# A change to a kernel

A Trainium2 kernel in Tile for eight cores. Each change is traced through the code before it is run; then its result is given, and at the end why.

## The inputs

From the reference program:

~~~python
kernel_name = 'mk_prb_d2_jaxref_r8_1374e3'
~~~

The reference program's inputs, by name, type and shape, before any split over the cores:

~~~text
L0_attn_x: bfloat16 [32, 256, 128]
L0_attn_W_qkv: bfloat16 [128, 384]
L0_attn_W_out: bfloat16 [128, 128]
L0_ffn_router_w: bfloat16 [64, 128]
L0_ffn_e_bias: bfloat16 [64]
L0_ffn_Wg: bfloat16 [64, 128, 64]
L0_ffn_Wu: bfloat16 [64, 128, 64]
L0_ffn_Wd: bfloat16 [64, 64, 128]
L0_ffn_SWg: bfloat16 [128, 128]
L0_ffn_SWu: bfloat16 [128, 128]
L0_ffn_SWd: bfloat16 [128, 128]
L1_attn_Wq: bfloat16 [128, 128]
L1_attn_bq: bfloat16 [128]
L1_attn_Wk: bfloat16 [128, 128]
L1_attn_bk: bfloat16 [128]
L1_attn_Wv: bfloat16 [128, 128]
L1_attn_bv: bfloat16 [128]
L1_attn_Wm1: bfloat16 [256, 128]
L1_attn_bm1: bfloat16 [128]
L1_attn_Wm2: bfloat16 [128, 128]
L1_attn_bm2: bfloat16 [128]
L1_attn_Wo: bfloat16 [256, 128]
L1_attn_bo: bfloat16 [128]
L1_ffn_gate_w: bfloat16 [8, 128]
L1_ffn_w1: bfloat16 [8, 256, 128]
L1_ffn_w2: bfloat16 [8, 128, 256]
L1_ffn_w3: bfloat16 [8, 256, 128]
~~~

## The kernel

This version passes the check below.

~~~python
import numpy as np
import ml_dtypes
import concourse.bass as bass
import concourse.tile as tile
from concourse import mybir
BF = mybir.dt.bfloat16
HF = mybir.dt.float16
I32 = mybir.dt.int32
U16 = mybir.dt.uint16
F32 = mybir.dt.float32
ACT = mybir.ActivationFunctionType
ALU = mybir.AluOpType
AX = mybir.AxisListType
def input_shard_spec():
    eight = (("core_a", "core_b", "hbm"), None, None)
    return {"L0_attn_x": eight, "L0_ffn_Wg": eight, "L0_ffn_Wu": eight, "L0_ffn_Wd": eight,
            "L1_ffn_w1": eight, "L1_ffn_w2": eight, "L1_ffn_w3": eight}
def _constants():
    P = np.arange(128)
    ident = np.eye(128, dtype=np.float32)
    blk = (P[:, None] // 8 == P[None, :] // 8).astype(np.float32)
    M2 = np.arange(256)
    caus = np.concatenate([np.where(M2[None, :] > 2 * P[:, None] + a, -1e30, 0.0) for a in range(2)], 1).astype(np.float32)
    inv = (1.0 / 500000.0 ** (np.arange(0, 8, 2, dtype=np.float32) / 8)).astype(np.float32)
    t = np.arange(256, dtype=np.float32)
    fr = t[:, None] * inv[None, :]
    emb = np.concatenate([fr, fr], -1)
    cos, sin = np.cos(emb), np.sin(emb)
    sc = 8.0 ** -0.5
    order = np.concatenate([2 * P, 2 * P + 1])
    cosq = np.tile(cos[order].T, (16, 1)) * sc
    sinq = np.tile(sin[order].T, (16, 1)) * sc
    ctk = cos.reshape(128, 16)
    stk = sin.reshape(128, 16)
    blkc = (P[:, None] // 8 == np.arange(16)[None, :]).astype(np.float32)
    cat = np.concatenate([ident, blk, blkc, cosq, sinq, ctk, stk], 1).astype(np.float16)
    E = np.arange(64)
    same = (E[:, None] % 2 == E[None, :] % 2).astype(np.float32)
    lower = same * (E[None, :] < E[:, None])
    rows = E[None, :].repeat(64, 0)
    cols = np.stack([32.0 * E, 64.0 * (E // 2), E % 2], 1)
    sort = np.concatenate([same, lower, cols, rows], 1).astype(np.float16)
    return np.concatenate([ident, caus], 1).astype(ml_dtypes.bfloat16), cat, sort
def kernel(tc, ins, outs):
    nc = tc.nc
    V, S, G, T, SY = nc.vector, nc.scalar, nc.gpsimd, nc.tensor, nc.sync
    out = outs[0]
    cb_np, ch_np, cs_np = _constants()
    constb = nc.inline_tensor(cb_np, name="kconstb")
    consth = nc.inline_tensor(ch_np, name="kconsth")
    consts_ = nc.inline_tensor(cs_np, name="kconsts")
    NCONST = ch_np.shape[1]
    coef_dr = nc.dram_tensor("coef_dr", [2, 64, 512], HF)
    gate_dr = nc.dram_tensor("gate_dr", [8, 1024], HF)
    ET = mybir.EngineType
    MAIN = 20
    CH = 4
    with (
        tc.tile_pool(name="w", bufs=1) as wp,
        tc.tile_pool(name="a", bufs=1) as ap_,
        tc.tile_pool(name="r", bufs=2) as rp,
        tc.tile_pool(name="r4", bufs=6) as r4,
        tc.tile_pool(name="cbp", bufs=7) as cbp,
        tc.tile_pool(name="pmp", bufs=1) as pmp,
        tc.tile_pool(name="bp", bufs=3) as bp,
        tc.tile_pool(name="ps", bufs=6, space=bass.MemoryType.PSUM) as pp,
        tc.tile_pool(name="pa", bufs=1, space=bass.MemoryType.PSUM) as pa,
    ):
        cnt = [0]
        def ps(shape=(128, 512), dt=F32):
            cnt[0] += 1
            return pp.tile(list(shape), dt, tag="ps", name=f"ps{cnt[0]}")
        def st(pool, shape, dt=HF, name=None, tag=None):
            cnt[0] += 1
            kw = {"tag": tag} if tag else {}
            return pool.tile(list(shape), dt, name=name or f"t{cnt[0]}", **kw)
        S.preload_act_table_set("natural_log_exp_and_others")
        x_sb = st(wp, [128, 8, 128], BF, name="x_sb")
        xr = ins["L0_attn_x"][:, :, :].rearrange("b (p h) d -> p b (h d)", p=128)
        cbf = st(wp, [128, 640], BF, name="cbf")
        rw_sb = st(wp, [64, 128], BF, name="rw_sb")
        eb_sb = st(wp, [128, 64], BF, name="eb_sb")
        ebc = st(wp, [64, 1], BF, name="ebc")
        csr = st(wp, [64, cs_np.shape[1]], name="csr")
        wqkv = st(wp, [128, 384], BF, name="wqkv")
        cst = st(wp, [128, NCONST], name="cst")
        SY.dma_start(out=x_sb[:, 0:4, :].rearrange("p (b h) d -> p b (h d)", b=2), in_=xr[:, 0:2, :])
        S.dma_start(out=ebc[:], in_=ins["L0_ffn_e_bias"][:].unsqueeze(1))
        SY.dma_start(out=rw_sb[:], in_=ins["L0_ffn_router_w"][:, :])
        S.dma_start(out=cbf[:, 0:128], in_=constb[:, 0:128])
        SY.dma_start(out=eb_sb[:], in_=ins["L0_ffn_e_bias"][:].unsqueeze(0).to_broadcast([128, 64]))
        S.dma_start(out=csr[:], in_=consts_[:, :])
        SY.dma_start(out=x_sb[:, 4:8, :].rearrange("p (b h) d -> p b (h d)", b=2), in_=xr[:, 2:4, :])
        swg, swu, swd = (st(wp, [128, 128], BF, name=n) for n in ("swg", "swu", "swd"))
        wout = st(wp, [128, 128], BF, name="wout")
        wg, wu = (st(bp, [128, 64, 64], BF, tag="big", name=n) for n in ("wg", "wu"))
        wd = st(bp, [128, 32, 128], BF, tag="big", name="wd")
        wsh = [st(wp, [128, 512], BF, name=f"wsh{k}") for k in range(3)]
        bcol = st(wp, [128, 4], BF, name="bcol")
        bo_sb = st(wp, [1, 128], BF, name="bo_sb")
        gw_sb = st(wp, [8, 128], BF, name="gw_sb")
        sq = {}
        for n in ("Wq", "Wk", "Wv", "Wm2"):
            sq[n] = st(wp, [128, 128], BF, name=n)
        for n in ("Wm1", "Wo"):
            sq[n] = st(wp, [128, 2, 128], BF, name=n)
        def mid_loads():
            SY.dma_start(out=swg[:], in_=ins["L0_ffn_SWg"][:, :])
            SY.dma_start(out=swu[:], in_=ins["L0_ffn_SWu"][:, :])
            SY.dma_start(out=swd[:], in_=ins["L0_ffn_SWd"][:, :])
            SY.dma_start(out=wout[:], in_=ins["L0_attn_W_out"][:, :])
        def late_loads():
            SY.dma_start(out=cbf[:, 128:640], in_=constb[:, 128:640])
            SY.dma_start(out=gw_sb[:], in_=ins["L1_ffn_gate_w"][:, :])
            for n in ("Wq", "Wk", "Wv", "Wm2"):
                SY.dma_start(out=sq[n][:], in_=ins["L1_attn_" + n][:, :])
            for n in ("Wm1", "Wo"):
                SY.dma_start(out=sq[n][:], in_=ins["L1_attn_" + n][:, :].rearrange("(a p) d -> p a d", p=128))
            for j, n in enumerate(("bq", "bv", "bm1", "bm2")):
                SY.dma_start(out=bcol[:, j:j + 1], in_=ins["L1_attn_" + n][:].unsqueeze(1))
            SY.dma_start(out=bo_sb[:], in_=ins["L1_attn_bo"][:].unsqueeze(0))
        l1raw = st(wp, [128, 3, 256], BF, name="l1raw")
        l1sh = st(wp, [128, 768], BF, name="l1sh")
        l1w = st(wp, [128, 8, 768], BF, name="l1w")
        def l1_loads():
            for k, n in enumerate(("w1", "w3")):
                SY.dma_start(out=l1raw[:, k, :], in_=ins["L1_ffn_" + n][0, :, :].rearrange("(p a) d -> p (a d)", a=2))
            SY.dma_start(out=l1raw[:, 2, :], in_=ins["L1_ffn_w2"][0, :, :])
        def l1_transpose():
            p = ps((128, 6, 128), BF)
            for q in range(6):
                k, aa = q // 2, q % 2
                T.transpose(p[:, q, :], l1raw[:, k, 128 * aa:128 * aa + 128] if k < 2 else l1raw[:, 2, aa::2], ident)
            S.copy(l1sh[:], p[:].rearrange("p q f -> p (q f)"))
        def l1_gather():
            with tc.collective(replica_groups=[list(range(8))], shared_outs=[l1w[:]], sems=1) as cc:
                (recv,) = cc.sems
                cc.remote_dma_broadcast_einops(l1w[:], l1sh[:], remote_sem=recv, repeat="R p f -> S p R f")
                cc.wait_inc(recv, 16, acquire=[l1w[:]])
        def l1_w(e, k, aa):
            return l1w[:, e, 256 * k + 128 * aa:256 * k + 128 * aa + 128]
        ident = cbf[:, 0:128]
        caus = cbf[:, 128:640]
        idh = cst[:, 0:128]
        blkc = cst[:, 128:272]
        cosq = cst[:, 272:528]
        sinq = cst[:, 528:784]
        ctk = cst[:, 784:800].rearrange("p (a j) -> p a j", a=2)
        stk = cst[:, 800:816].rearrange("p (a j) -> p a j", a=2)
        same, lower = csr[:, 0:64], csr[:, 64:128]
        ecol, dcol, parc = csr[:, 128:129], csr[:, 129:130], csr[:, 130:131]
        iota64 = csr[:, 131:195]
        def load_shards():
            for k, n in enumerate(("Wg", "Wu")):
                SY.dma_start(out=wsh[k][:].rearrange("p (e i) -> p e i", e=8), in_=ins["L0_ffn_" + n][:, :, :].rearrange("e h i -> h e i"))
            SY.dma_start(out=wsh[2][:].rearrange("p (s h) -> p s h", s=4), in_=ins["L0_ffn_Wd"][:, :, :].rearrange("(s b) i h -> (b i) s h", b=2))
            SY.dma_start(out=cst[:], in_=consth[:, :])
            SY.dma_start(out=wqkv[:], in_=ins["L0_attn_W_qkv"][:, :])
        def gather_weights(k):
            full = (wg, wu, wd)[k][:].rearrange("p a b -> p (a b)").rearrange("p (r f) -> p r f", r=8)
            with tc.collective(replica_groups=[list(range(8))], shared_outs=[full], sems=1) as cc:
                (recv,) = cc.sems
                cc.remote_dma_broadcast_einops(full, wsh[k][:], remote_sem=recv, repeat="R p f -> S p R f")
                cc.wait_inc(recv, 16, acquire=[full])
        load_shards()
        for k in range(3):
            gather_weights(k)
        accs = [pa.tile([128, 4, 128], F32, name=f"acc{z}") for z in range(2)]
        zrow = st(wp, [1, 640], BF, name="zrow")
        G.memset(zrow[:], 0.0)
        ones1 = st(wp, [1, 128], name="ones1")
        G.memset(ones1[:], 1.0)
        onec = st(wp, [128, 1], name="onec")
        G.memset(onec[:], 1.0)
        epsc = st(wp, [128, 4], F32, name="epsc")
        G.memset(epsc[:, 2:3], -1e-6)
        G.memset(epsc[:, 3:4], 1e-6)
        G.memset(epsc[:, 0:1], 1e-5)
        G.memset(epsc[:, 1:2], -1.0)
        def accmm(i, lhsT, rhs):
            T.matmul(accs[i // 4][:, i % 4, :], lhsT, rhs, start=False, stop=True, skip_group_check=True)
        for hb in range(2):
            T.matmul(accs[hb][:], zrow[:, 512:640], zrow[:, 0:512], start=True, stop=True, skip_group_check=True)
        rst = st(ap_, [64, 6], F32, name="rst")
        rmv = st(ap_, [64, 2], F32, name="rmv")
        V.bn_stats(rst[:], rw_sb[:])
        V.bn_aggr(rmv[:], rst[:])
        rwh, rwl = st(ap_, [64, 128], BF, name="rwh"), st(ap_, [64, 128], BF, name="rwl")
        V.tensor_scalar(rwh[:], rw_sb[:], rmv[:, 0:1], None, ALU.subtract)
        V.scalar_tensor_tensor(rwl[:], rw_sb[:], rmv[:, 0:1], rwh[:], ALU.subtract, ALU.subtract)
        p = ps((128, 2, 64), BF)
        T.transpose(p[:, 0, :], rwh[:], ident[0:64, 0:64])
        T.transpose(p[:, 1, :], rwl[:], ident[0:64, 0:64])
        rwT = st(ap_, [128, 2, 64], BF, name="rwT")
        S.copy(rwT[:], p[:])
        stt = st(ap_, [128, 8, 6], F32, name="bst")
        mv = st(ap_, [128, 8, 2], F32, name="mv")
        rstd = st(ap_, [128, 8], F32, name="rstd")
        lnv = st(ap_, [128, 8], F32, name="lnv")
        nmr = st(ap_, [128, 8], F32, name="nmr")
        nrs = st(ap_, [128, 8], F32, name="nrs")
        xn = st(ap_, [128, 8, 128], name="xn")
        xT = st(ap_, [128, 8, 128], BF, name="xT")
        xnT = st(ap_, [128, 1024], name="xnT")
        for hb in range(2):
            i4 = slice(4 * hb, 4 * hb + 4)
            p = ps((128, 4, 128), BF)
            for i in range(4 * hb, 4 * hb + 4):
                T.transpose(p[:, i - 4 * hb, :], x_sb[:, i, :], ident)
            S.copy(xT[:, i4, :], p[:])
        plog = ps((128, 8, 64))
        def ln0a(hb):
            i4 = slice(4 * hb, 4 * hb + 4)
            R4 = range(4 * hb, 4 * hb + 4)
            for i in R4:
                V.bn_stats(stt[:, i, :], x_sb[:, i, :])
            for i in R4:
                V.bn_aggr(mv[:, i, :], stt[:, i:i + 1, :])
            S.activation(lnv[:, i4], mv[:, i4, 1], ACT.Ln, bias=epsc[:, 0:1])
            S.activation(rstd[:, i4], lnv[:, i4], ACT.Exp, scale=-0.5)
            V.tensor_scalar(nrs[:, i4], rstd[:, i4], -1.0, None, ALU.mult)
            for i in R4:
                for j in range(2):
                    T.matmul(plog[:, i, :], xT[:, i, :], rwT[:, j, :], start=(j == 0), stop=(j == 1))
        def ln0b(hb, act):
            i4 = slice(4 * hb, 4 * hb + 4)
            R4 = range(4 * hb, 4 * hb + 4)
            V.tensor_tensor(nmr[:, i4], nrs[:, i4], mv[:, i4, 0], ALU.mult)
            for i in R4:
                if i % 4 < act:
                    S.activation(xn[:, i, :], x_sb[:, i, :], ACT.Identity, bias=nmr[:, i:i + 1], scale=rstd[:, i:i + 1])
                else:
                    V.tensor_scalar(xn[:, i, :], x_sb[:, i, :], mv[:, i, 0:1], rstd[:, i:i + 1], ALU.subtract, ALU.mult)
            p = ps((128, 4, 128), HF)
            for i in R4:
                T.transpose(p[:, i - 4 * hb, :], xn[:, i, :], idh)
            S.copy(xnT[:, 512 * hb:512 * hb + 512], p[:].rearrange("p a b -> p (a b)"))
        perm = idx = rrow = None
        def rank_experts():
            nonlocal perm, idx, rrow
            ebf = st(wp, [64, 1], F32, name="ebf")
            V.tensor_copy(ebf[:], ebc[:])
            parf = st(wp, [64, 1], F32, name="parf")
            V.tensor_copy(parf[:], parc)
            rk = st(wp, [64, 2], F32, name="rk")
            tmpr = st(wp, [64, 2, 64], name="tmpr")
            V.scalar_tensor_tensor(tmpr[:, 0, :], eb_sb[0:64, :], ebf[:], same, ALU.is_gt, ALU.mult, accum_out=rk[:, 0:1])
            V.scalar_tensor_tensor(tmpr[:, 1, :], eb_sb[0:64, :], ebf[:], lower, ALU.is_equal, ALU.mult, accum_out=rk[:, 1:2])
            rank = st(wp, [64, 1], F32, name="rank")
            V.tensor_tensor(rank[:], rk[:, 0:1], rk[:, 1:2], ALU.add)
            slotv = st(wp, [64, 1], F32, name="slotv")
            V.scalar_tensor_tensor(slotv[:], rank[:], 2.0, parf[:], ALU.mult, ALU.add)
            rank1 = st(wp, [64, 1], name="rank1")
            V.tensor_scalar(rank1[:], rank[:], 1.0, None, ALU.add)
            perm = st(wp, [64, 64], name="perm")
            V.tensor_scalar(perm[:], iota64, slotv[:], None, ALU.is_equal)
            yield
            pg_ = st(wp, [64, 4, 8, 16], name="pg_")
            S.copy(pg_[:], perm[:].rearrange("p (c j) -> p c j", c=4).unsqueeze(2).to_broadcast([64, 4, 8, 16]))
            pd_ = st(wp, [64, 2, 2, 4, 16], name="pd_")
            for b in range(2):
                S.copy(pd_[:, :, b, :, :], perm[:].rearrange("p (k s b) -> p k s b", k=2, b=2)[:, :, :, b].unsqueeze(2).to_broadcast([64, 2, 4, 16]))
            pidx = ps((128, 6))
            for c in range(4):
                T.matmul(pidx[:, c:c + 1], pg_[:, c, :, :].rearrange("p g j -> p (g j)"), ecol, start=True, stop=True)
            for c in range(2):
                T.matmul(pidx[:, 4 + c:5 + c], pd_[:, c, :, :, :].rearrange("p b g j -> p (b g j)"), dcol, start=True, stop=True)
            prow = ps((1, 64))
            T.matmul(prow[:], rank1[:], idh[0:64, 0:64], start=True, stop=True)
            yield
            idx = st(wp, [128, 4, 2], U16, name="idx")
            V.tensor_copy(idx[:, 0:2, :].rearrange("p a b -> p (a b)"), pidx[:, 0:4])
            V.tensor_copy(idx[:, 2:4, 0], pidx[:, 4:6])
            V.tensor_scalar(idx[:, 2:4, 1], pidx[:, 4:6], 32.0, None, ALU.add)
            rrow = st(wp, [1, 64], F32, name="rrow")
            V.tensor_copy(rrow[:], prow[:])
            yield
        ws = [[None] * 2 for _ in range(3)]
        def sort_weights(k, q):
            raw = (wg, wu, wd)[k]
            t = st(wp, [128, 32, 64], BF, name=f"ws{k}{q}")
            ws[k][q] = t
            r_ = raw[:].bitcast(F32)
            if k == 2:
                r_ = r_.rearrange("p s (q d) -> p (s q) d", q=2)
            G.indirect_copy(t[:].bitcast(F32), r_, idx[:, (2 if k == 2 else 0) + q, :], True)
        def pair_w(s):
            q, j = s // 16, s % 16
            return (ws[0][q][:, 2 * j:2 * j + 2, :].rearrange("p a b -> p (a b)"),
                    ws[1][q][:, 2 * j:2 * j + 2, :].rearrange("p a b -> p (a b)"),
                    ws[2][q][:].rearrange("p (q s) d -> p s q d", q=2)[:, j, :, :])
        coefs, coefTs, kreg = [], [None, None], [None, None]
        def router(hb):
            i4 = slice(4 * hb, 4 * hb + 4)
            sc = st(rp, [128, 4, 64], F32, tag="sc")
            for j in range(4):
                S.activation(sc[:, j, :], plog[:, 4 * hb + j, :], ACT.Exp, scale=nrs[:, 4 * hb + j:4 * hb + j + 1])
            S.activation(sc[:], sc[:], ACT.Ln, bias=1.0)
            S.activation(sc[:], sc[:], ACT.Exp, scale=-1.0)
            yield
            sfc = st(rp, [128, 4, 64], F32, tag="sfc")
            V.tensor_tensor(sfc[:], sc[:], eb_sb[:].unsqueeze(1).to_broadcast([128, 4, 64]), ALU.add)
            yield
            sv = sfc[:].rearrange("p t (g k) -> p (t g) k", k=8)
            h4, l4 = st(rp, [128, 32, 4], F32, tag="h4"), st(rp, [128, 32, 4], F32, tag="l4")
            V.tensor_tensor(h4[:], sv[:, :, 0:4], sv[:, :, 4:8], ALU.max)
            yield
            V.tensor_tensor(l4[:], sv[:, :, 0:4], sv[:, :, 4:8], ALU.min)
            yield
            h2, l2 = st(rp, [128, 32, 2], F32, tag="rh2"), st(rp, [128, 32, 2], F32, tag="rl2")
            V.tensor_tensor(h2[:], h4[:, :, 0:2], h4[:, :, 2:4], ALU.min)
            yield
            V.tensor_tensor(l2[:], l4[:, :, 0:2], l4[:, :, 2:4], ALU.max)
            yield
            V.tensor_tensor(l2[:], l2[:], h2[:], ALU.max)
            yield
            V.tensor_tensor(h2[:], h4[:, :, 0:2], h4[:, :, 2:4], ALU.max)
            yield
            g1, g2 = st(rp, [128, 32], F32, tag="g1"), st(rp, [128, 32], F32, tag="g2")
            V.tensor_tensor(g1[:], h2[:, :, 0], h2[:, :, 1], ALU.min)
            yield
            V.tensor_tensor(g2[:], l2[:, :, 0], l2[:, :, 1], ALU.max)
            yield
            V.tensor_tensor(g2[:], g2[:], g1[:], ALU.max)
            yield
            V.tensor_tensor(g1[:], h2[:, :, 0], h2[:, :, 1], ALU.max)
            yield
            gs = st(rp, [128, 4, 8], F32, tag="gs")
            V.tensor_tensor(gs[:].rearrange("p t g -> p (t g)"), g1[:], g2[:], ALU.add)
            yield
            gm8 = st(rp, [128, 4, 8], F32, tag="gm8")
            for j in range(4):
                V.max(gm8[:, j, :], gs[:, j, :])
            yield
            gmask = st(rp, [128, 32], F32, tag="gmask")
            V.tensor_tensor(gmask[:].rearrange("p (t g) -> p t g", g=8), gs[:], gm8[:, :, 3:4].to_broadcast([128, 4, 8]), ALU.is_ge)
            yield
            V.tensor_tensor(sv, sv, gmask[:].unsqueeze(2).to_broadcast([128, 32, 8]), ALU.mult)
            yield
            em8 = st(rp, [128, 4, 8], F32, tag="em8")
            rep = st(rp, [128, 4, 64], F32, tag="rep")
            ssum = st(rp, [128, 4], F32, tag="ssum")
            for j in range(4):
                V.max(em8[:, j, :], sfc[:, j, :])
            yield
            for j in range(4):
                V.match_replace(rep[:, j, :], em8[:, j, :], sfc[:, j, :], -1e30)
            yield
            for j in range(4):
                V.scalar_tensor_tensor(sc[:, j, :], rep[:, j, :], -1e29, sc[:, j, :], ALU.is_le, ALU.mult, accum_out=ssum[:, j:j + 1])
            yield
            V.tensor_scalar(ssum[:], ssum[:], 1e-20, 0.4, ALU.add, ALU.mult)
            yield
            V.reciprocal(ssum[:], ssum[:])
            yield
            coef = st(rp, [128, 4, 64], tag="coef")
            V.tensor_tensor(coef[:], sc[:], ssum[:].unsqueeze(2).to_broadcast([128, 4, 64]), ALU.mult)
            yield
            p = ps((64, 4, 128), HF)
            for j in range(4):
                T.transpose(p[:, j, :], coef[:, j, :], idh)
            pk = ps((1, 64))
            for j in range(4):
                T.matmul(pk[:], onec[:], coef[:, j, :], start=(j == 0), stop=(j == 3))
            ct = st(ap_, [64, 512], name=f"coefT{hb}")
            S.copy(ct[:], p[:].rearrange("p a b -> p (a b)"))
            coefTs[hb] = ct
            kv_ = st(rp, [1, 64], F32, tag="kv_")
            V.scalar_tensor_tensor(kv_[:], pk[:], 0.0, rrow[:], ALU.is_gt, ALU.mult)
            km = st(rp, [1, 1], F32, tag="km")
            V.tensor_reduce(km[:], kv_[:], AX.X, ALU.max)
            ki = st(ap_, [1, 1], I32, name=f"ki{hb}")
            V.tensor_copy(ki[:], km[:])
            kreg[hb] = ki
            yield
        cbt = {}
        def cb_view(hb, s):
            return cbt[(hb, s // CH)][:, s % CH, :]
        def cb_load(eng, hb, c0, n, dst):
            for b in range(2):
                src = coef_dr[hb, :, :].rearrange("(s b) t -> b s t", b=2)[b, c0:c0 + n, :].unsqueeze(0).to_broadcast([64, n, 512])
                eng.dma_start(out=dst[64 * b:64 * b + 64, 0:n, :], in_=src)
        def coef_dma(hb):
            p = ps((64, 512))
            T.matmul(p[:], perm[:], coefTs[hb][:], start=True, stop=True)
            cs_ = st(ap_, [64, 512], name=f"coefS{hb}")
            S.copy(cs_[:], p[:])
            SY.dma_start(out=coef_dr[hb, :, :], in_=cs_[:])
        def cb_main(hb, lo, hi):
            for c in range(lo, hi):
                t = cbt[(hb, c)] = st(cbp, [128, CH, 512], tag="cb", name=f"cb{hb}{c}")
                cb_load(SY, hb, CH * c, CH, t)
        wrot = st(ap_, [128, 256], BF, name="wrot")
        a = wrot[:].rearrange("p (h j) -> p h j", j=8)
        bsrc = wqkv[:, 0:256].rearrange("p (h j) -> p h j", j=8)
        G.tensor_scalar(a[:, :, 0:4], bsrc[:, :, 4:8], -1.0, None, ALU.mult)
        G.tensor_copy(a[:, :, 4:8], bsrc[:, :, 0:4])
        kf = st(ap_, [128, 8, 128], name="kf")
        vo = st(ap_, [128, 8, 144], name="vo")
        G.memset(vo[:, :, 128:144], 1.0)
        qf = st(ap_, [128, 1024], name="qf")
        lastexp = [None]
        def feat(fo, u1, u2):
            x0 = st(rp, [128, 512], tag="rx0")
            V.tensor_tensor(x0[:], u1[:], u2[:], ALU.add)
            ex = st(rp, [128, 512], tag="rex")
            lastexp[0] = S.activation(ex[:], x0[:], ACT.Exp)
            x1 = st(rp, [128, 512], tag="rx1")
            V.tensor_scalar(x1[:], x0[:], 1.0, None, ALU.add)
            yield
            V.scalar_tensor_tensor(fo, ex[:], 1.0, x1[:], ALU.min, ALU.max)
        def attn0(hb):
            i4 = slice(4 * hb, 4 * hb + 4)
            pk, pkr, pv = ps((128, 4, 128)), ps((128, 4, 128)), ps((128, 4, 128))
            for j in range(4):
                i = 4 * hb + j
                lt = xnT[:, 128 * i:128 * i + 128]
                T.matmul(pk[:, j, :], lt, wqkv[:, 128:256], start=True, stop=True)
                T.matmul(pkr[:, j, :], lt, wrot[:, 128:256], start=True, stop=True)
                T.matmul(pv[:, j, :], lt, wqkv[:, 256:384], start=True, stop=True)
            S.copy(vo[:, i4, 0:128], pv[:])
            pq, pqr = ps(), ps()
            T.matmul(pq[:], wqkv[:, 0:128], xnT[:, 512 * hb:512 * hb + 512], start=True, stop=True)
            T.matmul(pqr[:], wrot[:, 0:128], xnT[:, 512 * hb:512 * hb + 512], start=True, stop=True)
            yield
            t1, t2 = st(rp, [128, 512], tag="rt1"), st(rp, [128, 512], tag="rt2")
            for tt, pz, tb in ((t1, pk, ctk), (t2, pkr, stk)):
                for b2 in range(2):
                    V.tensor_tensor(
                        tt[:, 256 * b2:256 * b2 + 256].rearrange("p (a h j) -> p a h j", a=2, j=8),
                        pz[:, 2 * b2:2 * b2 + 2, :].rearrange("p a (h j) -> p a h j", j=8),
                        tb.unsqueeze(2).to_broadcast([128, 2, 16, 8]), ALU.mult)
            yield
            fk = feat(kf[:, i4, :].rearrange("p a b -> p (a b)"), t1, t2)
            next(fk)
            t1, t2 = st(rp, [128, 512], tag="rt1"), st(rp, [128, 512], tag="rt2")
            for tt, pz, tb in ((t1, pq, cosq), (t2, pqr, sinq)):
                V.tensor_tensor(tt[:].rearrange("p (b t) -> p b t", b=2), pz[:].rearrange("p (b t) -> p b t", b=2),
                                tb.unsqueeze(1).to_broadcast([128, 2, 256]), ALU.mult)
            yield
            fq = feat(qf[:, 512 * hb:512 * hb + 512], t1, t2)
            next(fq)
            yield
            drain([fk])
            drain([fq])
        def attn0_tail(hb):
            pkv = ps((128, 2, 144))
            for b2 in range(2):
                for j in range(2):
                    i = 4 * hb + 2 * b2 + j
                    T.matmul(pkv[:, b2, :], kf[:, i, :], vo[:, i, :], start=(j == 0), stop=(j == 1))
            kvm = st(rp, [128, 2, 144], tag="kvm")
            V.tensor_tensor(kvm[:], pkv[:], blkc.unsqueeze(1).to_broadcast([128, 2, 144]), ALU.mult)
            yield
            yield
            pn, pd = ps((128, 4, 128)), ps((128, 4, 16))
            for j in range(4):
                qs = qf[:, 512 * hb + 128 * j:512 * hb + 128 * j + 128]
                T.matmul(pd[:, j, :], qs, kvm[:, j // 2, 128:144], start=True, stop=True)
            for j in range(4):
                qs = qf[:, 512 * hb + 128 * j:512 * hb + 128 * j + 128]
                T.matmul(pn[:, j, :], qs, kvm[:, j // 2, 0:128], start=True, stop=True)
            dm = st(rp, [128, 4, 16], F32, tag="dm")
            V.tensor_scalar(dm[:], pd[:], 1e-6, None, ALU.max)
            V.reciprocal(dm[:], dm[:])
            yield
            on = st(rp, [128, 4, 128], tag="on")
            V.tensor_tensor(on[:].rearrange("p a (h j) -> p a h j", j=8), pn[:].rearrange("p a (h j) -> p a h j", j=8),
                            dm[:].unsqueeze(3).to_broadcast([128, 4, 16, 8]), ALU.mult)
            yield
            yield
            p = ps((128, 4, 128), HF)
            for j in range(4):
                T.transpose(p[:, j, :], on[:, j, :], idh)
            onT = st(rp, [128, 4, 128], tag="onT")
            S.copy(onT[:], p[:])
            yield
            yield
            for j in range(4):
                accmm(4 * hb + j, onT[:, j, :], wout[:])
            yield
        mulc = [0]
        lastmm = [None]
        def mul_eng(frac):
            mulc[0] += frac
            if mulc[0] >= 1:
                mulc[0] -= 1
                return G
            return V
        class Unit:
            def __init__(self, w, rhs, base, cbv=None, frac=0.0, nat=False, pre=None):
                self.w, self.rhs, self.base, self.cbv, self.frac, self.nat, self.pre = w, rhs, base, cbv, frac, nat, pre
            def a1(self):
                if self.pre:
                    self.pre()
                lg, lu, self.wd = self.w()
                rg, ru = self.rhs()
                pg, pu = ps(), ps()
                T.matmul(pg[:], lg, rg, start=True, stop=True)
                lastmm[0] = T.matmul(pu[:], lu, ru, start=True, stop=True).ins
                sg = st(rp, [128, 512], tag="sg")
                S.activation(sg[:], pg[:], ACT.Silu)
                self.pu, self.sg = pu, sg
            def a2(self):
                self.h = st(r4, [128, 512], tag="h")
                V.tensor_tensor(self.h[:], self.pu[:], self.sg[:], ALU.mult)
            def a3(self):
                if self.cbv is not None:
                    h2_ = st(r4, [128, 512], tag="h2")
                    mul_eng(self.frac).tensor_tensor(h2_[:], self.h[:], self.cbv(), ALU.mult)
                    self.h = h2_
            def b(self):
                unit_b(self.h, self.wd, self.base, self.nat)
        def unit_b(h, wdn, base, nat=False):
            for j in range(4):
                c0 = 256 * (j // 2) + j % 2
                accmm(base + j, h[:, c0:256 * (j // 2) + 256:2] if nat else h[:, 128 * j:128 * j + 128], wdn)
        def xh(hb):
            return xnT[:, 512 * hb:512 * hb + 512]
        def shared0(hb):
            return Unit(lambda: (swg[:], swu[:], swd[:]), lambda: (xh(hb), xh(hb)), 4 * hb)
        def routed0(hb, s, cbv, frac):
            return Unit(lambda: pair_w(s), lambda: (xh(hb), xh(hb)), 4 * hb, cbv, frac)
        def step(fillers):
            while fillers:
                try:
                    if lastmm[0] is None:
                        next(fillers[0])
                    else:
                        with tc.issue_after(lastmm[0]):
                            next(fillers[0])
                    return
                except StopIteration:
                    fillers.pop(0)
        def drain(fillers):
            while fillers:
                step(fillers)
        def run_units(units, fillers=(), lag=4, rest=True):
            lists = [f if isinstance(f, list) else [f] for f in fillers]
            lastmm[0] = None
            for n in range(len(units) + lag):
                if n < len(units):
                    units[n].a1()
                if 0 <= n - 1 < len(units):
                    units[n - 1].a2()
                if 0 <= n - 2 < len(units):
                    units[n - 2].a3()
                if n >= lag:
                    units[n - lag].b()
                for f in lists:
                    step(f)
            if rest:
                for f in lists:
                    drain(f)
        def chunks(hb):
            n = kreg[hb]
            K = nc.values_load(n[0:1, 0:1], min_val=0, max_val=32, engines=[ET.PE, ET.Activation, ET.DVE, ET.Pool])
            def extra(c0):
                if c0 >= 32:
                    return
                with tc.If(K > c0):
                    cx = st(ap_, [128, CH, 512], name=f"cx{hb}{c0}", tag="cxr")
                    cb_load(G, hb, c0, CH, cx)
                    run_units([routed0(hb, s, (lambda s=s: cx[:, s - c0, :]), 0.4) for s in range(c0, c0 + CH)])
                    extra(c0 + CH)
            extra(MAIN)
        sqT = fold = bqk = bm1f = bh = bl = gwT = None
        def prep_small():
            nonlocal sqT, fold, bqk, bm1f, bh, bl, gwT
            p = ps((128, 4, 128), BF)
            for j, n in enumerate(("Wq", "Wk", "Wv", "Wm2")):
                T.transpose(p[:, j, :], sq[n][:], ident)
            yield
            sqT = st(wp, [128, 4, 128], BF, name="sqT")
            S.copy(sqT[:], p[:])
            p = ps((128, 4, 128))
            T.matmul(p[:, 0, :], sqT[:, 0, :], sqT[:, 1, :], start=True, stop=True)
            T.matmul(p[:, 1, :], sqT[:, 2, :], sq["Wo"][:, 1, :], start=True, stop=True)
            T.matmul(p[:, 2, :], sqT[:, 3, :], sq["Wo"][:, 0, :], start=True, stop=True)
            T.matmul(p[:, 3, 0:1], sqT[:, 1, :], bcol[:, 0:1], start=True, stop=True)
            yield
            fold = st(wp, [128, 3, 128], name="fold")
            S.copy(fold[:, 0:2, :], p[:, 0:2, :])
            S.mul(fold[:, 2, :], p[:, 2, :], 0.25)
            bqk = st(wp, [128, 1], F32, name="bqk")
            V.tensor_copy(bqk[:], p[:, 3, 0:1])
            bm1f = st(wp, [128, 1], F32, name="bm1f")
            V.tensor_copy(bm1f[:], bcol[:, 2:3])
            p = ps((1, 128))
            T.matmul(p[:], bcol[:, 3:4], sq["Wo"][:, 0, :], start=True, stop=False)
            T.matmul(p[:], bcol[:, 1:2], sq["Wo"][:, 1, :], start=False, stop=False)
            T.matmul(p[:], ones1[:, 0:1], bo_sb[:], start=False, stop=True)
            bh, bl = st(wp, [1, 128], name="bh"), st(wp, [1, 128], name="bl")
            V.tensor_copy(bh[:], p[:])
            V.tensor_tensor(bl[:], p[:], bh[:], ALU.subtract)
            p = ps((128, 8), BF)
            T.transpose(p[:], gw_sb[:], ident[0:8, 0:8])
            gwT = st(wp, [128, 8], BF, name="gwT")
            V.tensor_copy(gwT[:], p[:])
            yield
        x1T = st(ap_, [128, 4, 260], name="x1T")
        G.memset(x1T[:, :, 0:4], 0.0)
        xn1 = st(ap_, [128, 8, 128], name="xn1")
        magic = st(wp, [128, 4], I32, name="magic")
        G.memset(magic[:], 0x5F3759DF)
        def x1tile(i):
            return x1T[:, i // 2, 4 + i % 2:260:2]
        def x1half(hb, w=0):
            return x1T[:, 2 * hb:2 * hb + 2, 4 - w:260 - w]
        def ln1(hb):
            acc = accs[hb]
            st1 = st(rp, [128, 4, 6], F32, tag="st1")
            mv1 = st(rp, [128, 4, 2], F32, tag="mv1")
            for i in range(4):
                V.bn_stats(st1[:, i, :], acc[:, i, :])
            yield
            for i in range(4):
                V.bn_aggr(mv1[:, i, :], st1[:, i:i + 1, :])
            ve = st(rp, [128, 4], F32, tag="ve")
            V.tensor_scalar(ve[:], mv1[:, :, 1], 1e-5, None, ALU.add)
            ti = st(rp, [128, 4], I32, tag="ti")
            V.tensor_scalar(ti[:], ve[:].bitcast(I32), 1, None, ALU.logical_shift_right)
            y0 = st(rp, [128, 4], I32, tag="y0")
            V.tensor_tensor(y0[:], magic[:], ti[:], ALU.subtract)
            yy = y0[:].bitcast(F32)
            for _ in range(2):
                a = st(rp, [128, 4], F32, tag="nra")
                V.tensor_tensor(a[:], yy, yy, ALU.mult)
                V.scalar_tensor_tensor(a[:], a[:], -0.5, ve[:], ALU.mult, ALU.mult)
                yield
                y1 = st(rp, [128, 4], F32, tag="nry")
                V.scalar_tensor_tensor(y1[:], a[:], 1.5, yy, ALU.add, ALU.mult)
                yy = y1[:]
            rs1 = yy
            nb1 = st(rp, [128, 4], F32, tag="nb1")
            V.scalar_tensor_tensor(nb1[:], mv1[:, :, 0], -1.0, rs1, ALU.mult, ALU.mult)
            yield
            for i in range(4):
                if i % 2:
                    S.activation(xn1[:, 4 * hb + i, :], acc[:, i, :], ACT.Identity, bias=nb1[:, i:i + 1], scale=rs1[:, i:i + 1])
                else:
                    V.tensor_scalar(xn1[:, 4 * hb + i, :], acc[:, i, :], mv1[:, i, 0:1], rs1[:, i:i + 1], ALU.subtract, ALU.mult)
            yield
            yield
            p = ps((128, 4, 128), HF)
            for j in range(4):
                T.transpose(p[:, j, :], xn1[:, 4 * hb + j, :], idh)
            S.copy(x1T[:, 2 * hb:2 * hb + 2, 4:260].rearrange("p b (c t) -> p b t c", t=2), p[:].rearrange("p (b t) c -> p b t c", b=2))
        gbs = [None, None]
        def gate(hb):
            pgt = ps((128, 4, 8))
            for i in range(4):
                T.matmul(pgt[:, i, :], x1tile(4 * hb + i), gwT[:], start=True, stop=True)
            yield
            lg = st(rp, [128, 4, 8], F32, tag="lg")
            V.tensor_copy(lg[:], pgt[:])
            gm = st(rp, [128, 4, 8], F32, tag="gm")
            for i in range(4):
                V.max(gm[:, i, :], lg[:, i, :])
            th = st(rp, [128, 4], F32, tag="th")
            V.tensor_tensor(th[:], gm[:, :, 1], gm[:, :, 0], ALU.subtract)
            yield
            S.activation(th[:], th[:], ACT.Tanh, scale=0.5)
            yield
            w2_ = st(rp, [128, 4], F32, tag="w2_")
            V.tensor_scalar(w2_[:], th[:], 0.5, 0.5, ALU.mult, ALU.add)
            c1 = st(rp, [128, 4, 8], F32, tag="c1")
            c2 = st(rp, [128, 4, 8], F32, tag="c2")
            V.tensor_tensor(c1[:], lg[:], gm[:, :, 0:1].to_broadcast([128, 4, 8]), ALU.is_ge)
            V.tensor_tensor(c1[:], c1[:], th[:].unsqueeze(2).to_broadcast([128, 4, 8]), ALU.mult)
            V.tensor_tensor(c2[:], lg[:], gm[:, :, 1:2].to_broadcast([128, 4, 8]), ALU.is_ge)
            V.tensor_tensor(c2[:], c2[:], w2_[:].unsqueeze(2).to_broadcast([128, 4, 8]), ALU.mult)
            gwt = st(rp, [128, 4, 8], tag="gwt")
            V.tensor_tensor(gwt[:], c2[:], c1[:], ALU.subtract)
            yield
            yield
            p = ps((8, 4, 128), HF)
            for i in range(4):
                T.transpose(p[:, i, :], gwt[:, i, :], idh)
            yield
            gT = st(rp, [8, 512], tag="gT")
            V.tensor_copy(gT[:].rearrange("p (b c t) -> p b t c", b=2, t=2), p[:].rearrange("p (b t) c -> p b t c", b=2))
            gbs[hb] = st(bp, [128, 8, 512], tag="big", name=f"gb{hb}")
            SY.dma_start(out=gate_dr[:, 512 * hb:512 * hb + 512], in_=gT[:])
            for c in range(2):
                SY.dma_start(out=gbs[hb][:, 4 * c:4 * c + 4, :],
                             in_=gate_dr[4 * c:4 * c + 4, 512 * hb:512 * hb + 512].unsqueeze(0).to_broadcast([128, 4, 512]))
        isd = float(1.0 / np.sqrt(128.0))
        qp = st(ap_, [128, 1024], name="qp")
        vp = st(ap_, [128, 8, 128], name="vp")
        def attn1(hb):
            p = ps()
            T.matmul(p[:], fold[:, 0, :], x1half(hb), start=True, stop=True)
            S.activation(qp[:, 512 * hb:512 * hb + 512], p[:], ACT.Identity, bias=bqk[:])
            p = ps((128, 4, 128))
            for j in range(4):
                b, c = 2 * hb + j // 2, j % 2
                T.matmul(p[:, j, :], x1T[:, b, 4 + 128 * c:132 + 128 * c], fold[:, 1, :], start=True, stop=True)
            S.copy(vp[:, 4 * hb:4 * hb + 4, :], p[:])
            yield
            yield
            m8 = st(rp, [128, 4, 8], F32, tag="m8")
            regs = []
            for b in (2 * hb, 2 * hb + 1):
                psc = ps((128, 2, 256))
                for a in range(2):
                    rg = psc[:, a, :]
                    T.matmul(rg, qp[:, 256 * b + a:256 * b + 256:2], x1T[:, b, 4:260], start=True, stop=False, skip_group_check=True)
                    T.matmul(rg, ident, caus[:, 256 * a:256 * a + 256], start=False, stop=True, skip_group_check=True)
                    V.max(m8[:, len(regs), :], rg)
                    regs.append(rg)
            yield
            nm = st(rp, [128, 4], F32, tag="nm")
            V.tensor_scalar(nm[:], m8[:, :, 0], -isd, None, ALU.mult)
            yield
            exs, rsum = [], st(rp, [128, 4], F32, tag="rsum")
            for k_, rg in enumerate(regs):
                ex = st(rp, [128, 256], F32, tag=("rt1", "rt2", "rx0", "rx1")[k_])
                S.activation(ex[:], rg, ACT.Exp, bias=nm[:, k_:k_ + 1], scale=isd)
                exs.append(ex)
            pbs = []
            yield
            for k_, rg in enumerate(regs):
                V.scalar_tensor_tensor(exs[k_][:], rg, m8[:, k_, 7:8], exs[k_][:], ALU.is_ge, ALU.mult, accum_out=rsum[:, k_:k_ + 1])
            V.reciprocal(rsum[:], rsum[:])
            yield
            for bb in range(2):
                pb = st(rp, [128, 2, 256], tag="rex")
                for a in range(2):
                    k_ = 2 * bb + a
                    V.tensor_scalar(pb[:, a, :], exs[k_][:], rsum[:, k_:k_ + 1], None, ALU.mult)
                pbs.append(pb)
            yield
            yield
            for bb in range(2):
                b = 2 * hb + bb
                p = ps((128, 2, 2, 128), HF)
                for a in range(2):
                    for c in range(2):
                        T.transpose(p[:, a, c, :], pbs[bb][:, a, 128 * c:128 * c + 128], idh)
                pT = st(rp, [128, 2, 2, 128], tag="kvm")
                S.copy(pT[:], p[:])
                pbs[bb] = pT
            yield
            yield
            for bb in range(2):
                b = 2 * hb + bb
                for a in range(2):
                    for c in range(2):
                        accmm(2 * b + a, pbs[bb][:, a, c, :], vp[:, 2 * b + c, :])
            yield
            for z in (bh, bl):
                T.matmul(accs[hb][:], ones1[:], z[:].unsqueeze(1).to_broadcast([1, 4, 128]), start=False, stop=True, skip_group_check=True)
            yield
        def local1(hb):
            pend = None
            for w in range(1, 5):
                p = ps()
                T.matmul(p[:], sq["Wm1"][:, 0, :], x1half(hb), start=True, stop=False)
                T.matmul(p[:], sq["Wm1"][:, 1, :], x1half(hb, w), start=False, stop=True)
                sw = st(rp, [128, 512], tag="on")
                S.activation(sw[:], p[:], ACT.Silu, bias=bm1f[:])
                if pend is not None:
                    unit_b(pend, fold[:, 2, :], 4 * hb, True)
                pend = sw
                yield
            unit_b(pend, fold[:, 2, :], 4 * hb, True)
            yield
        def gather(hb):
            y = st(ap_, [128, 4, 128], BF, name=f"y{hb}")
            V.tensor_copy(y[:], accs[hb][:])
            every = st(bp, [128, 8, 512], BF, tag="big", name=f"every{hb}")
            with tc.collective(replica_groups=[list(range(8))], shared_outs=[every[:]], sems=1) as cc:
                (recv,) = cc.sems
                cc.remote_dma_broadcast_einops(every[:], y[:].rearrange("p a b -> p (a b)"), remote_sem=recv, repeat="R p f -> S p R f")
                cc.wait_inc(recv, 16, acquire=[every[:]])
            ov = out[:, :, :].rearrange("(r z b) (p h) d -> z p r b (h d)", z=2, b=2, p=128)
            for r in range(8):
                SY.dma_start(out=ov[hb][:, r, :, :], in_=every[:, r, :].rearrange("p (b d) -> p b d", b=2))
        def alternate(*gs):
            gs = list(gs)
            while gs:
                for g in list(gs):
                    try:
                        next(g)
                    except StopIteration:
                        gs.remove(g)
        PAD = {ET.Pool}
        def moe1(hb, pool_from):
            xcs = {}
            def mkxc(e):
                if e < 8 and e not in xcs:
                    xc = st(r4, [128, 2, 256], tag="xc")
                    (G if e >= pool_from else V).tensor_tensor(xc[:], x1half(hb), gbs[hb][:, e, :].rearrange("p (b t) -> p b t", b=2), ALU.mult)
                    xcs[e] = xc
            def mk(e, aa):
                def pre():
                    for z in range(3):
                        mkxc(e + z)
                return Unit(lambda: (l1_w(e, 0, aa), l1_w(e, 1, aa), l1_w(e, 2, aa)), lambda: (x1half(hb), xcs[e][:]),
                            4 * hb, nat=True, pre=pre if aa == 0 else None)
            return [mk(e, aa) for e in range(8) for aa in range(2)]
        with tc.manual_schedule(engines=PAD):
            ln0a(0)
            rk_ = rank_experts()
            next(rk_)
            r0, r1 = router(0), router(1)
            next(r0)
            ln0a(1)
            next(rk_)
            next(r1)
            ln0b(0, 4)
            next(rk_)
            a0, a1 = attn0(0), attn0(1)
            l1_loads()
            for _ in range(6):
                next(r0)
            ln0b(1, 4)
            next(a0)
            for q in range(2):
                for k in range(3):
                    sort_weights(k, q)
            drain([r0])
            coef_dma(0)
            mid_loads()
            cb_main(0, 0, 5)
            l1_transpose()
            for i in range(8):
                accmm(i, xT[:, i, :], ident)
            next(a1)
            alternate(a0, a1)
            late_loads()
            def route1():
                yield from r1
                coef_dma(1)
                cb_main(1, 0, 2)
                yield
            rt = [route1()]
            with tc.issue_after(lastexp[0].ins):
                run_units([shared0(0), shared0(1)] + [routed0(0, s, (lambda s=s: cb_view(0, s)), 0.6 if s < 14 else 0.0) for s in range(MAIN)],
                          [[attn0_tail(0), prep_small()], [attn0_tail(1)], rt, rt])
        l1_gather()
        cb_main(1, 2, 5)
        chunks(0)
        f0 = [ln1(0), gate(0), attn1(0)]
        g0 = [local1(0)]
        with tc.manual_schedule(engines=PAD):
            run_units([routed0(1, s, (lambda s=s: cb_view(1, s)), 0.6 if s > 3 else 0.0) for s in range(MAIN)], [f0], rest=False)
        chunks(1)
        f1 = [ln1(1), gate(1), local1(1), attn1(1)]
        with tc.manual_schedule(engines=PAD):
            run_units(moe1(0, 0), [f0 + g0, f1], rest=False)
            drain(f0)
            drain(g0)
        gather(0)
        with tc.manual_schedule(engines=PAD):
            run_units(moe1(1, 4), [f1])
        gather(1)
~~~

## The check

Each version is built for the chip and then run in the instruction-level simulator with its race detector on. The run must end, and the outputs must be finite and agree with the reference within bounds. A version can fail by a data race, a semaphore race, a deadlock, NaN or inf, wrong values, a read of memory that it has not written, or a refusal by the build. The simulator fills memory that was never written with NaN and refuses most reads of bytes that still belong to an earlier tile. Tile gives a tile its slot at its first write; tiles of one tag take their slots in the order in which the code first writes them, while other ready work may be reordered; a deadlock over slots is found when the kernel is built. The race detector takes semaphore waits and drains, with what follows from them, as order. Queue order serves between TensorE's matmuls and transposes, except in the row-tile case below; on another engine it does not order a compute instruction's write after an earlier compute instruction's read, whatever the distance. It also counts as data races, when nothing orders them, two engines on one PSUM bank and 32-partition quadrant, reads included; two matmuls from different row tiles of one tiling mode into one bank and quadrant; and two Pool instructions in which different Q7 cores both read or both write the same 16 partitions, the cores being counted from each operand's start partition. A wait on an engine's compute instruction covers its earlier compute instructions. Most reads of SBUF or PSUM bytes last written under another tensor's name are refused, padding included.

## Change 1, to the kernel above

~~~diff
--- before.py
+++ after.py
@@ -785,7 +785,7 @@
                         next(g)
                     except StopIteration:
                         gs.remove(g)
-        PAD = {ET.Pool}
+        PAD = {ET.Pool, ET.DVE, ET.PE, ET.Activation}
         def moe1(hb, pool_from):
             xcs = {}
             def mkxc(e):
~~~

### Trace

1. The diff has one hunk. It alters `PAD = {ET.Pool}` to `{ET.Pool, ET.DVE, ET.PE, ET.Activation}`. The set goes to the four `tc.manual_schedule(engines=PAD)` blocks. No tile, shape, index, tag, bank or semaphore line changes. Only the order in which the scheduler may issue changes.

2. What does the argument do? The body of `manual_schedule` is not printed. Its name and argument say that the listed engines keep the written order. The kept `with tc.issue_after(lastmm[0])` in `step` fits this: it adds PE order edges, which would be idle had PE been ordered already. The reading used below is per-engine program order for DVE, PE and Activation, added to Pool. Ready DVE work can then no longer overtake earlier DVE work.

3. Can program order clash with data dependencies? Each value is written in the code before it is read, so true dependencies agree with it. The remaining hazard is slots: a first write needs a release whose last reader is written later on the same engine, or is on another engine and in turn waits for that write. Tags must be walked.

4. PSUM tag "ps", 6 slots, at `next(a1)`. `next(a0)` writes pk, pkr, pv, pq, pqr, and `S.copy(vo[...], pv[:])` frees pv, leaving 4 live. The router's p and pk make 6 and are read at once, as are the tiles of `coef_dma` and `l1_transpose`. Then a1 writes pk and pkr (6 live) and needs a slot for pv. Is that a cycle? The readers of a0's pk and pkr are the DVE multiplies of a0's second stage, and no DVE instruction in `next(a1)` stands before them. DVE runs ahead and frees two slots for pv and pq; the ACT copy of pv frees one for pqr. This closes without a cycle, provided that order is per engine.

5. The SBUF tags of `feat`, in pool `rp` with `bufs=2`. Each call takes one "rx0", one "rex" and one "rx1" tile before its `yield`; the reader `V.scalar_tensor_tensor(fo, ex[:], 1.0, x1[:], ALU.min, ALU.max)` comes after it. Running `alternate(a0, a1)`:
   - Trip 1: a0, then a1, write t1 and t2.
   - Trip 2: a0 does `next(fk)`: rx1 tile 1, rex tile 1. a1 does `next(fk)`: rx1 tile 2, rex tile 2.
   - Trip 3: a0 does `next(fq)`: rx1 tile 3, rex tile 3. Then a1 does `next(fq)`: tiles 4.
   - Trip 4: a0 does `drain([fk])`, the first reader of rx1 tile 1 and rex tile 1.

6. Can rx1 tile 3 get a slot in trip 3? Both slots hold tiles 1 and 2. Tile 1 is released only after a0's `drain([fk])`, tile 2 only after a1's. Both readers are DVE instructions of trip 4. The writer of tile 3 is `V.tensor_scalar(x1[:], x0[:], 1.0, None, ALU.add)`, also on DVE, in trip 3. Under written order on DVE, that write must issue before the read that frees its slot.

7. Could something else release the slot? `x1` has no other reader, and the tag "rx1" is not used again until `attn1`. After its `yield` the generator `fk` is advanced only by `drain([fk])`; `lastmm[0]` is None there, and `step` simply calls `next`. The slot count is 2 from `tc.tile_pool(name="r", bufs=2)`. Nothing breaks the cycle. Before the change DVE was free: the `scalar_tensor_tensor` for fk needed only ex and x1, so it could be issued ahead of the third x1 write.

8. The "rex" tag has the same pressure: ACT's third Exp waits for the same trip-4 DVE reads, which stand behind the stuck x1 write. That is the same cycle through a second tag.

9. The remaining tags in brief. "rt1" and "rt2": `feat` reads the old pair on DVE before the new pair is written, so no clash. "sg" is read one trip later, with 2 slots. "h" lives about four trips in 6 slots. In `run_units`, pu, pg and the fillers' pn tiles reach about 5 of 6 "ps" slots. `local1(0)` ends before `local1(1)` starts, so "on" holds. No race arises, since dependencies are still tracked.

10. Forecast: the first manual block cannot be scheduled. DVE's third "rx1" write waits on a slot that only later DVE instructions free. This is independent of timing, and a slot deadlock is found at build. The remaining doubt is the unseen meaning of `engines=`.

Verdict before the run: it deadlocks (chance of passing: 7 in 100).

### Result

The version deadlocked.

~~~text
concourse.bass_interp.DeadlockException: Deadlock detected!
Tile t139_547 (needed by I-548, InstActivation from kernel.py::407) is waiting for a slot of tag 'rex' of pool 'r' (bufs=2); all of that tag's slots are held by t129_527, t134_537.
Tile t140_549 (needed by I-550, InstTensorScalarPtr from kernel.py::409) is waiting for a slot of tag 'rx1' of pool 'r' (bufs=2); all of that tag's slots are held by t130_529, t135_539.
If the tiles on a line above must be live at the same time, raise bufs= for their tag or give some of them another tag.
Core 0, ins I-552, InstTensorTensor from kernel.py::405 deadlocked waiting for instruction I-550, InstTensorScalarPtr from kernel.py::409 to start in instruction I-552
Core 0, ins I-554, InstActivation from kernel.py::407 deadlocked waiting for instruction I-552, InstTensorTensor from kernel.py::405 to complete in instruction I-554
Core 0, ins I-554, InstActivation from kernel.py::407 deadlocked waiting for instruction I-548, InstActivation from kernel.py::407 to start in instruction I-554
Core 0, ins I-556, InstTensorScalarPtr from kernel.py::409 deadlocked waiting for instruction I-552, InstTensorTensor from kernel.py::405 to complete in instruction I-556
Core 0, ins I-556, InstTensorScalarPtr from kernel.py::409 deadlocked waiting for instruction I-550, InstTensorScalarPtr from kernel.py::409 to start in instruction I-556
Core 0, ins I-557, InstTensorScalarPtr from kernel.py::411 deadlocked waiting for instruction I-556, InstTensorScalarPtr from kernel.py::409 to start in instruction I-557
Core 0, ins I-558, InstTensorScalarPtr from kernel.py::411 deadlocked waiting for instruction I-548, InstActivation from kernel.py::407 to complete in instruction I-558
Core 0, ins I-558, InstTensorScalarPtr from kernel.py::411 deadlocked waiting for instruction I-550, InstTensorScalarPtr from kernel.py::409 to complete in instruction I-558
[cut]
~~~

## Trying a fix

Steps 5 to 8 found it: t139_547 ('rex') and t140_549 ('rx1') are a0's `fq` tiles, t129_527/t134_537 and t130_529/t135_539 the held `fk` tiles. The `fk` reads must precede the `fq` writes; moving `drain([fk])` up does this for both tags. The message is cut.

~~~diff
--- before.py
+++ after.py
@@ -439,8 +439,8 @@
                                 tb.unsqueeze(1).to_broadcast([128, 2, 256]), ALU.mult)
             yield
+            drain([fk])
             fq = feat(qf[:, 512 * hb:512 * hb + 512], t1, t2)
             next(fq)
             yield
-            drain([fk])
             drain([fq])
         def attn0_tail(hb):
~~~

Each half now reads its `fk` tiles before writing its `fq` tiles, so at most 2 tiles of "rx1" and "rex" are live, one per half, and no space is added. The later manual blocks hold at most 2 "sg", 4 "h" and about 5 "ps" tiles; the 7-tile stretch at `next(a1)` is freed by DVE, which is not behind it. A slot cycle hidden further on is the remaining risk, and a small one. Chance of passing: 86 in 100.

The patched version passed the check.

The run confirms that the check passes with the wider `PAD` kept whole; it was not run on a chip and does not test the forecast's counts. The patch cures the slot cycle, giving up `fq`'s start ahead of `fk`'s last DVE step. "The `fk` reads must precede the `fq` writes" holds only while both share fewer than four slots: other tags for `fq`, or `bufs=4`, would lift the cycle too where SBUF has the room. Three slots would not, since `a1` writes its `fq` tiles in the same trip, before any `fk` read.

## Why change 1 failed

The check's statement on slots decides: a tile takes its slot at its first write, so with both slots of a tag held that write waits for a release. If every releasing read is written later on the same engine as that write, and the engine is kept in order, the release never comes. The same lines stand in the passing kernel; there only Pool was held in order, so DVE could issue the freeing reads ahead of the third `x1` write.

On a chip. The build stops while the instructions are being ordered, so no program exists and nothing reaches a chip.

The trace in hindsight. Steps 5 to 7 decided it, and they hold: they find both slots of "rx1" held when the third write comes, with the first freeing read one trip later. Step 8's second tag is in the message too, but its closing words go too far: "rex" closes no cycle of its own. The third Exp is on ACT, and the DVE read that frees its slot, I-557, does not wait for it; that read is held only by the stuck "rx1" write.

Step 2 rested on the unprinted body of `manual_schedule`. The lines saying that I-557 waits for I-556 and I-552 for I-550 "to start" settle that doubt for DVE: it keeps the written order. The printed lines show nothing of PE, and the fault does not turn on it.

The patched version bears out what steps 4 and 9 conclude: it keeps the wider `PAD`, and no other tag and no PSUM slot blocks it. Their counts were not tested one by one. The trace named no second fault, and the run showed none.

To carry over. When a change holds more engines to the written order, walk each tag: count the tiles first written before the first reader that frees one, across interleaved generators, and compare that with `bufs`. If all slots are held and every freeing read is written later than the write that needs the slot, on the same ordered engine, that is a deadlock. If the reads are on another engine, it is one only when they in turn wait for that write.
